# A change to a kernel

A Trainium2 kernel in raw Bass. Each change is traced through the code before it is run; then its result is given, and at the end why.

## The inputs

From the reference program:

~~~python
kernel_name = 'mk_flamingo_gated_d1_seqx_r2_8cf811'
~~~

The reference program's inputs, by name, type and shape:

~~~text
x: float32 [2, 2048, 512]
ctx_1024: float32 [2, 77, 512]
mask_BxS_ff1: float32 [2, 2048]
mask_BxS2_ik0: int32 [2, 77]
g_xattn: float32 [1]
g_ffn: float32 [1]
L0_xattn_Ws: float32 [512, 512]
L0_xattn_W: float32 [512, 512]
L0_xattn_w: float32 [512, 1]
L0_xattn_b: float32 [1, 512]
L0_xattn_Wcw: float32 [1, 512]
L0_xattn_bcw: float32 [1]
L0_xattn_Wcb: float32 [1, 512]
L0_xattn_bcb: float32 [1]
L0_ffn_clip_x: float32 [1]
L0_ffn_clip_down: float32 [1]
L0_ffn_w_gate: float32 [1408, 512]
L0_ffn_w_up: float32 [1408, 512]
L0_ffn_w_down: float32 [512, 1408]
~~~

## The kernel

This version passes the check below. Parts that the changes do not touch are left out, as marked.

~~~python
import concourse.bass as bass
from concourse import mybir
from contextlib import ExitStack
def flamingo_gated_block(nc, x, ctx_in, q_mask, g_xattn, g_ffn, Ws, W, w, b, Wcw, bcw, Wcb, bcb,
                         clip_x, clip_down, w_gate, w_up, w_down, out, h_spill):
    f32 = mybir.dt.float32
    bf16 = mybir.dt.bfloat16
    i32 = mybir.dt.int32
    ALU = mybir.AluOpType
    ACT = mybir.ActivationFunctionType
    AX = mybir.AxisListType.X
    B, S, D = x.shape
    T = ctx_in.shape[1]
    I = w_gate.shape[0]
    P = 128
    TILES = B * S // P
    BT = S // P
    EC = D // P
    IC = I // P
    RB = B * S // 512
    BTL = 4
    SLOTS = 6
    SPILLED = RB - SLOTS
    NEG = -1e30
    PAD = -3e38
    EPS = 1e-5
    QMAX = 127.0
    MAGIC = 12582912.0
    PIECES = B * EC * T
    PER_B = EC * T
    UNIT, NSLOT = 3, 3
    RING = UNIT * NSLOT
    NUNIT = -(-PIECES // UNIT)
    EARLY = 2 * UNIT
    KG = -(-T // 32)
# ... lines 36 to 41 left out
    with stack:
        def sb(name, shape, dt=f32):
            return stack.enter_context(nc.sbuf_tensor(name, shape, dt))
        def sem(name):
            return stack.enter_context(nc.semaphore(name))
# ... lines 47 to 64 left out
        FIT = EC * I // D
        def x_first(i):
            return early[:, i * D:(i + 1) * D] if i < FIT else late[:, (i - FIT) * D:(i - FIT + 1) * D]
        aux = sb("aux", [P, 7680])
        w_sb = aux[:, 0:2048].rearrange("p (k e) -> p k e", k=EC)
        xs = aux[:, 2048:4096].rearrange("p (s c) -> p s c", s=4)
        wstage = aux[:, 4096:4096 + I]
        wq_sb = aux[:, 5504:5504 + I // 2].bitcast(bf16)
        txtT = aux[:, 4096:4096 + EC * B * T].rearrange("p (k n) -> p k n", k=EC)
        wcb_bc = aux[:, 4736:4736 + 2 * EC * P].rearrange("p (c k m) -> p c k m", c=2, k=EC)
        prod = aux[:, 6272:6272 + 2 * Q4 * KG * 32].rearrange("p (c t n) -> p c t n", c=2, t=Q4)
        sd_bc = aux[:, 4096:4608].rearrange("p (k c) -> p k c", k=EC)
# ... lines 77 to 84 left out
        ident = sb("ident", [P, P])
        identb = sb("identb", [P, P], bf16)
        bcast = sb("bcast", [P, P])
        atxt = sb("atxt", [P, EC, B * T])
        crow = sb("crow", [P, 2, B, KG * 32])
        wslide = sb("wslide", [P, EC, 63])
        rows16 = sb("rows16", [4 * EC, P])
# ... lines 92 to 102 left out
        rstd = sb("rstd", [P, TILES])
        ta = sb("ta", [P, TILES])
        tb = sb("tb", [P, TILES])
        mxn = sb("mxn", [P, TILES])
        mstd = sb("mstd", [P, TILES])
        smx = sb("smx", [P, Q4, Q4])
        block_sums = sb("block_sums", [P, 3, Q4])
        soft = sb("soft", [P, 3, TILES])
        num, den = soft[:, 0:2, :], soft[:, 2, :]
        gate_ws = sb("gate_ws", [P, 2, TILES])
        resA = sb("resA", [P, TILES])
        resB = sb("resB", [P, TILES])
        alpha = sb("alpha", [P, TILES])
        beta = sb("beta", [P, TILES])
        gmax = sb("gmax", [P, 4])
        wsc = sb("wsc", [P, 4])
        sgu = sb("sgu", [P, IC, 2])
        sgux = sb("sgux", [P, IC, 2])
        sd = sb("sd", [P, EC])
        hm = sb("hm", [P, RB * IC])
        ps = stack.enter_context(nc.psum_tensor("ps", [P, 8 * 512], f32))
        def bank(k):
            return ps[:, k * 512:(k + 1) * 512]
        def bankb(k):
            return bank(k).bitcast(bf16)
        TB, FB, WB, AB, SOFTB = (3, 4), (5, 6), (7, 4), (2, 0, 1, 7), (3, 4, 5, 6)
        y_ready = sem("y_ready")
        out_stored = [sem(f"out_stored{k}") for k in range(3)]
        x_in = [sem(f"x_in{k}") for k in range(BT // 2)]
        xs_in = [sem(f"xs_in{k}") for k in range(4)]
        w_in = [sem(f"w_in{k}") for k in range(2)]
        ws_in = [sem(f"ws_in{k}") for k in range(2)]
        text_in = sem("text_in")
        wq_ready = sem("wq_ready")
        wt_in = sem("wt_in")
        alpha_ready = sem("alpha_ready")
        xu_ready = sem("xu_ready")
        xt_in = [sem(f"xt_in{k}") for k in range(3)]
        h_ready = sem("h_ready")
        h_stored = [sem(f"h_stored{k}") for k in range(SPILLED)]
        x1_ready = sem("x1_ready")
        hq_low = sem("hq_low")
        hq_ready = sem("hq_ready")
        h_loaded = [sem(f"h_loaded{k}") for k in range(SPILLED)]
        cols_in = sem("cols_in")
        cols_transposed = sem("cols_transposed")
        cols_ready = sem("cols_ready")
        pool_step = sem("pool_step")
        consts_ready = sem("consts_ready")
        wslide_ready = sem("wslide_ready")
        scal_in = sem("scal_in")
        mask_in = sem("mask_in")
# ... lines 155 to 158 left out
        projected = sem("projected")
        xnT_ready = sem("xnT_ready")
        feat_ready = sem("feat_ready")
        max_ready = sem("max_ready")
# ... lines 163 to 179 left out
        xn_ready = sem("xn_ready")
        wc_spread = sem("wc_spread")
        txt_transposed = sem("txt_transposed")
        txt_copied = sem("txt_copied")
        txt_projected = sem("txt_projected")
        atxt_ready = sem("atxt_ready")
        crow_projected = sem("crow_projected")
        crow_ready = sem("crow_ready")
        rho_copied = sem("rho_copied")
        rho_transposed = sem("rho_transposed")
        smx_ready = sem("smx_ready")
        soft_step = sem("soft_step")
        wt_step = sem("wt_step")
        wq_transposed = sem("wq_transposed")
        wq_copied = sem("wq_copied")
        mstd_step = sem("mstd_step")
        sd_spread = sem("sd_spread")
        max_spread = sem("max_spread")
        max_transposed = sem("max_transposed")
        sd_transposed = sem("sd_transposed")
        scol_ready = sem("scol_ready")
        down_done = sem("down_done")
        block = stack.enter_context(nc.Block())
        order2 = list(range(SPILLED, RB)) + list(range(SPILLED))
        slot2 = [rb % SLOTS for rb in range(SPILLED, RB)] + [SPILLED % SLOTS + k for k in range(SPILLED)]
        cuts = ((0, 3), (3, 6), (6, 9), (9, IC))
        NC = len(cuts)
        LAG = RING + 1
        MAX0_AT = {8 + 2 * i: i for i in range(BT)}
        STATS_AT = {84 + 4 * i: i for i in range(BT)}
        CHAIN_AT = 150
        NORM_AT = {172 + 7 * i: i for i in range(BT)}
        MAX1_AT = {at + 2: i for at, i in NORM_AT.items()}
        COPY_AT = {at + LAG: i for at, i in NORM_AT.items()}
        FEAT_AT = {}
        for ph in range(1, B * EC):
            first = (ph - 1) * T
            turns = {3: (2, 4, 14, 16), 4: (14, 16, 30, 58)}.get(ph, (24, 26, 38, 40))
            for part in range(Q4):
                FEAT_AT[first + turns[part]] = (ph, part)
        FEAT_COPY_AT = {at + LAG: f for at, f in FEAT_AT.items()}
        JOBS = [("gu", i) for i in range(IC)] + [("d", i) for i in range(EC)]
        NJOB = len(JOBS)
        QUANT_AT = dict(zip((50, 64, 80, 96, 112, 128, 200, 220, 262, 365, 378, 400, 445, 475, 522), range(NJOB)))
        WT_AT = {at + 1: j for at, j in QUANT_AT.items()}
        WCOPY_AT = {at + 1 + LAG: j for at, j in QUANT_AT.items()}
        WT_BYTES = [16 if kind == "d" else 32 for kind, _ in JOBS]
        RHO_AT = PER_B + RING
        SHIFT_AT = {PER_B + 14 + UNIT * c: c for c in range(Q4)}
        EXP_AFTER = {at // UNIT + 2: c for at, c in SHIFT_AT.items()}
        SUMS_AT = {at + 24: c for at, c in SHIFT_AT.items()}
        MSTD_AT, SD_AT = 530, 545
        def store_out(sp, n):
            rb, j = order2[n // 4], n % 4
            sp.wait_ge(y_ready, n + 1)
            sp.dma_start(out_rows[(4 * rb + j) * P:(4 * rb + j + 1) * P, :], y[:, n % 3, :])\
              .then_inc(out_stored[n % 3], 16)
        @block.sync
        def _(sp):
            def x_pair(g):
                for i in (2 * g, 2 * g + 1):
                    sp.dma_start(x_first(i), x_rows[i * P:(i + 1) * P, :]).then_inc(x_in[g], 16)
            def text_weights(part, cols):
                sp.dma_start(ws_sb[:, :, cols], Ws.rearrange("(k p) e -> p k e", p=P)[:, :, cols]).then_inc(ws_in[part], 16)
            def feat_weights(part, cols):
                sp.dma_start(w_sb[:, :, cols], W.rearrange("(k p) e -> p k e", p=P)[:, :, cols]).then_inc(w_in[part], 16)
            sp.dma_start(rows16[0:EC, :], w.rearrange("(k p) o -> k (p o)", p=P)).then_inc(cols_in, 16)
            for c, src in enumerate((b, Wcw, Wcb)):
                sp.dma_start(rows16[EC * (c + 1):EC * (c + 2), :], src.rearrange("o (k p) -> (o k) p", p=P))\
                  .then_inc(cols_in, 16)
            sp.dma_start(txt, ctx_in.rearrange("b t d -> t b d")).then_inc(text_in, 16)
            x_pair(0)
            x_pair(1)
            text_weights(0, slice(0, P))
            feat_weights(0, slice(0, P))
            for g in range(2, BT // 2):
                x_pair(g)
            text_weights(1, slice(P, D))
            feat_weights(1, slice(P, D))
            def x_again(n):
                i = n % BT
                sp.dma_start(xs[:, i % 4, :], x_rows[(BT + i) * P:(BT + i + 1) * P, :]).then_inc(xs_in[i % 4], 16)
            def weight_in(job):
                kind, row = JOBS[job]
                if kind == "d":
                    sp.dma_start(wstage[:, :], w_down[row * P:(row + 1) * P, :]).then_inc(wt_in, 16)
                else:
                    sp.dma_start(wstage[:, 0:D], w_gate[row * P:(row + 1) * P, :]).then_inc(wt_in, 16)
                    sp.dma_start(wstage[:, D:2 * D], w_up[row * P:(row + 1) * P, :]).then_inc(wt_in, 16)
            for n in range(4):
                x_again(n)
            sp.wait_ge(crow_projected, 1)
            weight_in(0)
            for p in range(PIECES):
                if p in STATS_AT:
                    i = STATS_AT[p]
                    sp.wait_ge(stats_ready, BT + i + 1)
                    x_again(i + 4)
                if p in MAX1_AT and MAX1_AT[p] + 4 < BT:
                    i = MAX1_AT[p]
                    sp.wait_ge(max_ready, i + 1)
                    sp.wait_ge(xn_transposed, BT + i + 1)
                    x_again(i + 4)
                if p in QUANT_AT and QUANT_AT[p] + 1 < NJOB:
                    sp.wait_ge(wq_ready, QUANT_AT[p] + 1)
                    weight_in(QUANT_AT[p] + 1)
            sp.wait_ge(max_ready, BT)
            sp.wait_ge(xn_transposed, TILES)
            for n in range(TILES):
                if n >= 3:
                    sp.wait_ge(xu_ready, n - 2)
                sp.dma_start(xt[:, n % 3, :], x_rows[n * P:(n + 1) * P, :]).then_inc(xt_in[n % 3], 16)
                r, c = n // 4 - 2, n % 4
                if 0 <= r < SPILLED:
                    sp.wait_ge(h_ready, IC * (r + 1))
                    cut = slice(*cuts[c])
                    sp.dma_start(h_spill[r][:, cut, :], h_slots[:, r, cut, :]).then_inc(h_stored[r], 16)
            for n in range(TILES):
                q, j = n // 4, n % 4
                rb = order2[q]
                m = TILES + n
                sp.wait_ge(x1_ready, n - 2) if n >= 3 else sp.wait_ge(xu_ready, TILES - 2 + n)
                sp.dma_start(xt[:, m % 3, :], x_rows[(4 * rb + j) * P:(4 * rb + j + 1) * P, :])\
                  .then_inc(xt_in[m % 3], 16)
# ... lines 304 to 317 left out
        def _(pool):
# ... lines 319 to 323 left out
            pool.wait_ge(pool_step, 3)
            nc.gpsimd.tensor_copy(identb[:, :], ident[:, :]).then_inc(consts_ready, 1)
            nc.gpsimd.memset(crow[:, :, :, :], 0.0).then_inc(consts_ready, 1)
            pool.wait_ge(cols_ready, 1)
            nc.gpsimd.tensor_copy(wslide[:, :, 31:32], wcol.unsqueeze(2)).then_inc(wslide_ready, 1)
            for c, src in enumerate((g_xattn, g_ffn, clip_x, clip_down, bcw, bcb)):
                pool.dma_start(scal[:, c:c + 1], src.partition_broadcast(P)).then_inc(scal_in, 16)
            for part in range(Q4):
                for k in range(KG):
                    n = min(32, T - 32 * k)
                    pool.dma_start(maski[32 * part:32 * part + n, k, :], q_mask[:, 32 * k:32 * k + n].rearrange("b g -> g b"),
                                   allow_slow_non_contiguous=True).then_inc(mask_in, 16)
        @block.scalar
        def _(act):
            def copy_first(i):
                act.wait_ge(xn_transposed, i + 1)
                nc.scalar.activation(xnT[:, :, i * P:(i + 1) * P], bank(TB[i % 2]).rearrange("p (k c) -> p k c", k=EC),
                                     ACT.Identity).then_inc(xnT_ready, 1)
            def copy_feat_first(part):
                act.wait_ge(projected, part + 1)
                nc.scalar.activation(feat[:, 0, part * 512:(part + 1) * 512], bank(FB[part % 2]), ACT.Identity)\
                  .then_inc(feat_ready, 1)
            def early_tanh(part):
                act.wait_ge(feat_ready, part + 1)
                act.wait_ge(atxt_ready, 1)
                cols = slice(part * 512, (part + 1) * 512)
                for t in range(EARLY):
                    last = nc.scalar.activation(ring[:, t, cols], feat[:, 0, cols], ACT.Tanh, bias=atxt[:, 0, t:t + 1])
                    if part == Q4 - 1 and t % UNIT == UNIT - 1:
                        last.then_inc(tanh_done, 1)
# ... lines 354 to 365 left out
            def exp_scores(bt, c):
                act.wait_ge(shifted, Q4 * bt + c + 1)
                nc.scalar.activation(e_sb[:, c, :], e_sb[:, c, :], ACT.Exp).then_inc(exp_done, 1)
            for u in range(EARLY // UNIT, NUNIT):
                n = min(UNIT, PIECES - u * UNIT)
                at = UNIT * (u % NSLOT)
                act.wait_ge(sums_ready, u * UNIT + n - EARLY)
                nc.scalar.activation(ring[:, at:at + n, :], ring[:, at:at + n, :], ACT.Tanh).then_inc(tanh_done, 1)
                if u in EXP_AFTER:
                    exp_scores(0, EXP_AFTER[u])
# ... lines 376 to 384 left out
            def scale_x(n):
                act.wait_ge(xt_in[n % 3], 16 * (n // 3 + 1))
                if n >= 2:
                    act.wait_ge(xq_ready, n - 1)
                nc.scalar.activation(xu[:, n % 2, :], xt[:, n % 3, :], ACT.Identity, bias=beta[:, n:n + 1],
                                     scale=alpha[:, n:n + 1]).then_inc(xu_ready, 1)
            def copy_xqT(n):
                rb, j = n // 4, n % 4
                act.wait_ge(xq_transposed, n + 1)
                if rb >= 2 and j == 0:
                    act.wait_ge(up_done, IC * (rb - 1))
                nc.scalar.activation(xqT[:, rb % 2, :, j * P:(j + 1) * P],
                                     bankb(6 + n % 2)[:, 0:D].rearrange("p (k c) -> p k c", k=EC),
                                     ACT.Identity).then_inc(xqT_ready, 1)
# ... lines 399 to 416 left out
            def scale_h(q, j):
                if q >= SLOTS and j == 0:
                    act.wait_ge(h_loaded[q - SLOTS], 16 * NC)
                part = h_slots[:, slot2[q], :, j * P:(j + 1) * P]
                nc.scalar.activation(part, part, ACT.Copy, scale=gmax[:, 3:4], bias=MAGIC).then_inc(hu_ready, 1)
            def residual(n):
                m = TILES + n
                rb, j = order2[n // 4], n % 4
                g = 4 * rb + j
                act.wait_ge(xt_in[m % 3], 16 * (m // 3 + 1))
                if n >= 4:
                    act.wait_ge(y_ready, n - 3)
                nc.scalar.activation(x1[:, n % 4, :], xt[:, m % 3, :], ACT.Identity, bias=resB[:, g:g + 1],
                                     scale=resA[:, g:g + 1]).then_inc(x1_ready, 1)
# ... lines 431 to 438 left out
        def _(dve):
            steps = [0]
            def link(ins):
                steps[0] += 1
                ins.then_inc(dve_step, 1)
                dve.wait_ge(dve_step, steps[0])
            v = nc.vector
            def move(dst, src):
                return v.tensor_scalar(dst, src, 1.0, None, ALU.mult)
            def chained(lead, ops):
                for k, op in enumerate(ops):
                    if k:
                        dve.wait_ge(dve_chain, lead + k)
                    ins = op()
                    ins.then_inc(dve_chain, 1)
            def rsqrt_ops(o, a, tmp):
                ops = [lambda: v.tensor_scalar(tmp.bitcast(i32), a.bitcast(i32), 1, None, ALU.logical_shift_right),
                       lambda: v.tensor_scalar(o.bitcast(i32), tmp.bitcast(i32), -1.0, float(0x5f3759df),
                                               ALU.mult, ALU.add)]
                for _ in range(3):
                    ops += [lambda: v.tensor_tensor(tmp, o, o, ALU.mult),
                            lambda: v.scalar_tensor_tensor(tmp, tmp, -0.5, a, ALU.mult, ALU.mult),
                            lambda: v.scalar_tensor_tensor(o, tmp, 1.5, o, ALU.add, ALU.mult)]
                return ops
            def mean_rstd_ops(s):
                st, mn, vr, rs, a, c = bn[:, s, :], mean[:, s], var[:, s], rstd[:, s], ta[:, s], tb[:, s]
                return [lambda: v.tensor_tensor(mn, st[:, :, 1], st[:, :, 4], ALU.add),
                        lambda: v.tensor_scalar(mn, mn, 0.5, None, ALU.mult),
                        lambda: v.tensor_tensor(a, st[:, :, 1], st[:, :, 4], ALU.subtract),
                        lambda: v.scalar_tensor_tensor(a, a, 0.25, a, ALU.mult, ALU.mult),
                        lambda: v.tensor_tensor(c, st[:, :, 2], st[:, :, 5], ALU.add),
                        lambda: v.scalar_tensor_tensor(vr, c, 1.0 / D, a, ALU.mult, ALU.add),
                        lambda: v.tensor_scalar(c, vr, EPS, None, ALU.add)] + rsqrt_ops(rs, c, a)
            STAT = 7 + 2 + 3 * 3
            def stats_of(src, i):
                v.bn_stats(bn[:, i, :], src).then_inc(stats_ready, 1)
            def block_stats(first, n, turn):
                dve.wait_ge(stats_ready, first + n)
                chained(STAT * turn, mean_rstd_ops(slice(first, first + n)))
            def normalise(buf, i, turn):
                dve.wait_ge(dve_chain, STAT * (turn + 1))
                v.tensor_scalar(buf, buf, mean[:, i:i + 1], rstd[:, i:i + 1], ALU.subtract, ALU.mult)\
                 .then_inc(xn_ready, 1)
            def row_max(buf, i):
                dve.wait_ge(xn_ready, i + 1)
                return v.tensor_reduce(mxn[:, i:i + 1], buf, AX, ALU.max, apply_absolute_value=True)
            v.memset(negm[:, :, :], PAD)
            dve.wait_ge(cols_transposed, 1)
            v.tensor_copy(cols16[:, :, :], bank(7)[:, 0:4 * EC].rearrange("p (c k) -> p c k", c=4))\
             .then_inc(cols_ready, 1)
            dve.wait_ge(txt_transposed, 1)
            v.tensor_copy(txtT[:, 0:2, :], bank(0)[:, 0:2 * B * T].rearrange("p (k n) -> p k n", k=2))
            v.tensor_copy(txtT[:, 2:4, :], bank(1)[:, 0:2 * B * T].rearrange("p (k n) -> p k n", k=2))\
             .then_inc(txt_copied, 1)
            def first_stats(g0, g1, turn):
                for g in range(g0, g1):
                    dve.wait_ge(x_in[g], 32)
                    for i in (2 * g, 2 * g + 1):
                        stats_of(x_first(i), i)
                block_stats(2 * g0, 2 * (g1 - g0), turn)
                for i in range(2 * g0, 2 * g1):
                    normalise(x_first(i), i, turn)
            def text_bias(e):
                dve.wait_ge(txt_projected, e + 1)
                v.tensor_scalar(atxt[:, e, :], bank(AB[e])[:, 0:B * T],
                                bcol[:, e:e + 1], None, ALU.add).then_inc(atxt_ready, 1)
            first_stats(0, 2, 0)
            first_stats(2, 4, 1)
            text_bias(0)
            first_stats(4, BT // 2, 2)
            dve.wait_ge(cols_ready, 1)
            v.tensor_copy(wcb_bc, cwcol.unsqueeze(3).to_broadcast([P, 2, EC, P])).then_inc(wc_spread, 1)
            dve.wait_ge(mask_in, 16 * Q4 * KG)
            full = T // 32
            v.tensor_scalar(negm[:, 0:full, :], maski[:, 0:full, :], -NEG, NEG, ALU.mult, ALU.add)
            for part in range(Q4):
                rows = slice(32 * part, 32 * part + T - 32 * full)
                v.tensor_scalar(negm[rows, full:KG, :], maski[rows, full:KG, :], -NEG, NEG, ALU.mult, ALU.add)
            for e in range(1, EC):
                text_bias(e)
            dve.wait_ge(crow_projected, 1)
            dve.wait_ge(consts_ready, 2)
            v.tensor_copy(crow[:, :, :, 0:T], bank(TB[0])[:, 0:2 * B * T].rearrange("p (c b t) -> p c b t", c=2, b=B))\
             .then_inc(crow_ready, 1)
            def add_text(p):
                ph, t = p // T, p % T
                bt, e = ph // EC, ph % EC
                if p >= RING:
                    dve.wait_ge(scored, p - RING + 1)
                v.tensor_scalar(ring[:, p % RING, :], feat[:, ph % 2, :], atxt[:, e, bt * T + t:bt * T + t + 1], None,
                                ALU.add).then_inc(sums_ready, 1)
            def copy_xnT(i):
                dve.wait_ge(xn_transposed, BT + i + 1)
                dve.wait_ge(projected, Q4 * EC)
                v.tensor_copy(xnT[:, :, i * P:(i + 1) * P], bank(TB[i % 2]).rearrange("p (k c) -> p k c", k=EC))\
                 .then_inc(xnT_ready, 1)
            def copy_feat(ph, part):
                n = Q4 * ph + part
                dve.wait_ge(projected, n + 1)
                move(feat[:, ph % 2, part * 512:(part + 1) * 512], bank(FB[n % 2])).then_inc(feat_ready, 1)
            def soft_rho(bt):
                dve.wait_ge(scored, PER_B * (bt + 1))
                for k in range(KG):
                    v.tensor_scalar(rho_sb[:, k, :], bank(k), negm[:, k, bt:bt + 1], None, ALU.add).then_inc(rho_copied, 1)
            def by_tile(t):
                return t.rearrange("p (k r g) -> p r k g", k=KG, r=Q4)
            def soft_shift(bt, c):
                n = Q4 * bt + c
                dve.wait_ge(rho_transposed, n + 1)
                scores = by_tile(bank(SOFTB[c])[:, 0:KG * P])
                v.tensor_reduce(smx[:, c, :], scores, mybir.AxisListType.XY, ALU.max).then_inc(smx_ready, 1)
                dve.wait_ge(smx_ready, n + 1)
                v.tensor_tensor(e_sb[:, c, :].rearrange("p (r k g) -> p r k g", r=Q4, k=KG), scores,
                                smx[:, c, :].unsqueeze(2).unsqueeze(3).to_broadcast([P, Q4, KG, 32]),
                                ALU.subtract).then_inc(shifted, 1)
            def soft_sums(bt, c):
                n = Q4 * bt + c
                dve.wait_ge(exp_done, n + 1)
                e3 = e_sb[:, c, :].rearrange("p (r t) -> p r t", r=Q4)
                cr = crow[:, :, bt, :]
                v.tensor_tensor(prod, e3.unsqueeze(1).to_broadcast([P, 2, Q4, KG * 32]),
                                cr.unsqueeze(2).to_broadcast([P, 2, Q4, KG * 32]), ALU.mult).then_inc(soft_step, 1)
# ... lines 561 to 565 left out
                dve.wait_ge(soft_step, 3 * n + 2)
                tiles = soft[:, :, BT * bt:BT * (bt + 1)].rearrange("p n (r c) -> p n r c", c=Q4)
                move(tiles[:, :, :, c], block_sums[:, :, :]).then_inc(soft_step, 1)
            def quantise_weights(job):
                kind, row = JOBS[job]
                parts, width = (1, I) if kind == "d" else (2, 2 * D)
                lead = 4 * job
                step = width // parts
                whole = wstage[:, 0:width]
                dve.wait_ge(wt_in, sum(WT_BYTES[:job + 1]))
                def scaled():
                    for c in range(parts):
                        part = wstage[:, c * step:(c + 1) * step]
                        last = v.tensor_scalar(part, part, wsc[:, 2 + c:3 + c], MAGIC, ALU.mult, ALU.add)
                    return last
                for k, op in enumerate((
                        lambda: v.tensor_reduce(wsc[:, 0:parts], whole.rearrange("p (c d) -> p c d", c=parts), AX,
                                                ALU.max, apply_absolute_value=True),
                        lambda: v.tensor_scalar(wsc[:, 0:parts], wsc[:, 0:parts], 1.0 / QMAX, None, ALU.mult),
                        lambda: v.reciprocal(wsc[:, 2:2 + parts], wsc[:, 0:parts]),
                        scaled)):
                    if k:
                        dve.wait_ge(wt_step, lead + k)
                    op().then_inc(wt_step, 1)
                dve.wait_ge(wt_step, lead + 4)
                if job:
                    dve.wait_ge(wq_transposed, job)
                v.tensor_scalar(wq_sb[:, 0:width], whole, MAGIC, QMAX, ALU.subtract, ALU.min).then_inc(wq_ready, 1)
                if kind == "d":
                    move(sd[:, row:row + 1], wsc[:, 0:1])
                else:
                    move(sgu[:, row, :], wsc[:, 0:2])
            def copy_weights(job):
                kind, row = JOBS[job]
                cols = slice(row * P, (row + 1) * P)
                dve.wait_ge(wq_transposed, job + 1)
                if kind == "d":
                    move(wd[:, 0:8, cols], bankb(WB[0]).rearrange("p (j c) -> p j c", j=8))
                    move(wd[:, 8:IC, cols], bankb(WB[1])[:, 0:(IC - 8) * P]
                         .rearrange("p (j c) -> p j c", j=IC - 8)).then_inc(wq_copied, 1)
                else:
                    move(wgu8[:, :, cols], bankb(WB[0]).rearrange("p (j c) -> p j c", j=2 * EC)).then_inc(wq_copied, 1)
            for p in range(EARLY, PIECES):
                if p in MAX0_AT:
                    i = MAX0_AT[p]
                    row_max(x_first(i), i)
                if p in STATS_AT:
                    i = STATS_AT[p]
                    dve.wait_ge(xs_in[i % 4], 16 * (i // 4 + 1))
                    stats_of(xs[:, i % 4, :], BT + i)
                if p == CHAIN_AT:
                    block_stats(BT, BT, 3)
                if p in COPY_AT:
                    copy_xnT(COPY_AT[p])
                if p in NORM_AT:
                    i = NORM_AT[p]
                    dve.wait_ge(xs_in[i % 4], 16 * (BT // 4 + i // 4 + 1))
                    normalise(xs[:, i % 4, :], BT + i, 3)
                if p in MAX1_AT:
                    i = MAX1_AT[p]
                    row_max(xs[:, i % 4, :], BT + i).then_inc(max_ready, 1)
                if p in FEAT_COPY_AT:
                    ph, part = FEAT_COPY_AT[p]
                    copy_feat(ph, part)
                if p in WCOPY_AT:
                    copy_weights(WCOPY_AT[p])
                if p in QUANT_AT:
                    quantise_weights(QUANT_AT[p])
                if p == RHO_AT:
                    soft_rho(0)
                if p in SHIFT_AT:
                    soft_shift(0, SHIFT_AT[p])
                if p in SUMS_AT:
                    soft_sums(0, SUMS_AT[p])
                if p == MSTD_AT:
                    v.tensor_scalar(mstd[:, :], var[:, :], EPS, None, ALU.add).then_inc(mstd_step, 1)
                    dve.wait_ge(mstd_step, 1)
                    v.tensor_tensor(mstd[:, :], mstd[:, :], rstd[:, :], ALU.mult).then_inc(mstd_step, 1)
                    dve.wait_ge(mstd_step, 2)
                    v.tensor_tensor(mstd[:, :], mstd[:, :], mxn[:, :], ALU.mult)
                    dve.wait_ge(gates_ready, 1)
                    v.tensor_scalar(sig[:, :], sig[:, :], 1.0, None, ALU.add).then_inc(mstd_step, 1)
                    dve.wait_ge(mstd_step, 3)
                    v.reciprocal(sig[:, :], sig[:, :])
                if p == SD_AT:
                    v.tensor_copy(sd_bc, sd[:, :].unsqueeze(2).to_broadcast([P, EC, P])).then_inc(sd_spread, 1)
                if p == SD_AT + LAG + 1:
                    dve.wait_ge(sd_transposed, 1)
                    v.tensor_copy(scol, bank(TB[0])).then_inc(scol_ready, 1)
                if p % T == 0:
                    dve.wait_ge(feat_ready, Q4 * (p // T + 1))
                if p == EARLY:
                    dve.wait_ge(feat_ready, Q4)
                    dve.wait_ge(atxt_ready, EC)
                add_text(p)
            soft_rho(1)
            for c in range(Q4):
                soft_shift(1, c)
            for c in range(Q4):
                soft_sums(1, c)
            dve.wait_ge(soft_step, 3 * Q4 * B)
            link(v.reciprocal(den[:, :], den[:, :]))
            v.tensor_tensor(num[:, :, :], num[:, :, :], den[:, :].unsqueeze(1).to_broadcast([P, 2, TILES]), ALU.mult)\
             .then_inc(soft_done, 1)
            dve.wait_ge(ws_ready, 1)
            link(v.tensor_tensor(ta[:, :], gate_ws[:, 0, :], rstd[:, :], ALU.mult))
            link(v.tensor_scalar(resA[:, :], ta[:, :], tg[:, 0:1], 1.0, ALU.mult, ALU.add))
            link(v.tensor_tensor(resB[:, :], resA[:, :], resA[:, :], ALU.mult))
            link(v.tensor_tensor(resB[:, :], resB[:, :], var[:, :], ALU.mult))
            link(v.tensor_scalar(resB[:, :], resB[:, :], EPS, None, ALU.add))
            for op in rsqrt_ops(alpha[:, :], resB[:, :], tb[:, :]):
                link(op())
            link(v.tensor_tensor(alpha[:, :], alpha[:, :], resA[:, :], ALU.mult))
            link(v.tensor_tensor(tb[:, :], mstd[:, :], alpha[:, :], ALU.mult))
            def scale_of(src, c, turn):
                link(v.tensor_reduce(gmax[:, 0:1], src, AX, ALU.max, apply_absolute_value=True))
                v.tensor_copy(bcast[:, :], gmax[:, 0:1].to_broadcast([P, P])).then_inc(max_spread, 1)
                dve.wait_ge(max_transposed, turn)
                link(v.tensor_reduce(gmax[:, 1:2], bank(6)[:, 0:P], AX, ALU.max))
                link(v.tensor_scalar(gmax[:, 2:3], gmax[:, 1:2], sig[:, c:c + 1], 1.0 / QMAX, ALU.mult, ALU.mult))
                link(v.reciprocal(gmax[:, 3:4], gmax[:, 2:3]))
# ... lines 687 to 690 left out
            def quantise_x(n):
                dve.wait_ge(xu_ready, n + 1)
                link(v.tensor_scalar(xu[:, n % 2, :], xu[:, n % 2, :], MAGIC, MAGIC + QMAX, ALU.add, ALU.min))
                if n >= 2:
                    dve.wait_ge(xq_transposed, n - 1)
                v.tensor_scalar(xq[:, n % 2, :], xu[:, n % 2, :], MAGIC - QMAX - 1.0, MAGIC, ALU.max, ALU.subtract)\
                 .then_inc(xq_ready, 1)
# ... lines 698 to 702 left out
            for rb in range(RB):
                for i in range(IC):
# ... lines 705 to 714 left out
                    v.tensor_reduce(hm[:, m:m + 1], h_slots[:, rb % SLOTS, i, :], AX, ALU.max,
                                    apply_absolute_value=True).then_inc(dve_step, 1)
                    steps[0] += 1
            dve.wait_ge(dve_step, steps[0])
# ... lines 719 to 721 left out
            def clip_low(q, j):
                rows = slice(j * P, (j + 1) * P)
                dve.wait_ge(hu_ready, 4 * q + j + 1)
                if q >= 2:
                    dve.wait_ge(down_done, 4 * (q - 2) + j + 1)
                v.tensor_scalar(hq[:, q % 2, :, rows], h_slots[:, slot2[q], :, rows], MAGIC - QMAX - 1.0, MAGIC,
                                ALU.max, ALU.subtract).then_inc(hq_low, 1)
            def clip_high(q, j):
                rows = slice(j * P, (j + 1) * P)
                dve.wait_ge(hq_low, 4 * q + j + 1)
                v.tensor_scalar(hq[:, q % 2, :, rows], hq[:, q % 2, :, rows], QMAX, None, ALU.min)\
                 .then_inc(hq_ready, 1)
            for j in range(4):
# ... lines 735 to 749 left out
                    v.tensor_tensor(y[:, n % 3, :], y[:, n % 3, :], x1[:, n % 4, :], ALU.add).then_inc(y_ready, 1)
        @block.tensor
        def _(pe):
            mm = nc.tensor.matmul
            def transpose_rows(buf, i):
                pe.wait_ge(xn_ready, i + 1)
                if i >= 2:
                    pe.wait_ge(xnT_ready, i - 1)
                for k in range(EC):
                    last = nc.tensor.transpose(bank(TB[i % 2])[:, k * P:(k + 1) * P], buf[:, k * P:(k + 1) * P], ident[:, :])
                last.then_inc(xn_transposed, 1)
            def project(ph, part):
                n, e = Q4 * ph + part, ph % EC
                pe.wait_ge(xnT_ready, BT * (ph // EC) + 4 * (part + 1))
                if n >= 2:
                    pe.wait_ge(feat_ready, n - 1)
                for k in range(EC):
                    last = mm(bank(FB[n % 2]), w_sb[:, k, e * P:(e + 1) * P], xnT[:, k, part * 512:(part + 1) * 512],
                              start=(k == 0), stop=(k == EC - 1))
                last.then_inc(projected, 1)
            def project_text(e):
                for k in range(EC):
                    last = mm(bank(AB[e])[:, 0:B * T], ws_sb[:, k, e * P:(e + 1) * P],
                              txtT[:, k, :], start=(k == 0), stop=(k == EC - 1))
                last.then_inc(txt_projected, 1)
            pe.wait_ge(consts_ready, 1)
            pe.wait_ge(cols_in, 64)
            nc.tensor.transpose(bank(7)[:, 0:4 * EC], rows16[:, :], ident[0:4 * EC, 0:4 * EC])\
              .then_inc(cols_transposed, 1)
            pe.wait_ge(text_in, 16)
            for k in range(EC):
                for bt in range(B):
                    col = (k % 2) * B * T + bt * T
                    last = nc.tensor.transpose(bank(k // 2)[:, col:col + T], txt[:, bt, k * P:(k + 1) * P],
                                               ident[0:T, 0:T])
            last.then_inc(txt_transposed, 1)
            for i in range(4):
                transpose_rows(x_first(i), i)
            pe.wait_ge(w_in[0], 16)
            project(0, 0)
            pe.wait_ge(txt_copied, 1)
            pe.wait_ge(ws_in[0], 16)
            project_text(0)
            for part in range(1, Q4):
                for i in range(4 * part, 4 * part + 4):
                    transpose_rows(x_first(i), i)
                project(0, part)
            pe.wait_ge(atxt_ready, 1)
            pe.wait_ge(ws_in[1], 16)
            for e in range(1, EC):
                project_text(e)
            pe.wait_ge(wc_spread, 1)
            pe.wait_ge(xnT_ready, BT)
            for c in range(2):
                for k in range(EC):
                    last = mm(bank(TB[0])[:, c * B * T:(c + 1) * B * T], wcb_bc[:, c, k, :], txtT[:, k, :],
                              start=(k == 0), stop=(k == EC - 1))
            last.then_inc(crow_projected, 1)
            pe.wait_ge(wslide_ready, 1)
            pe.wait_ge(atxt_ready, EC)
            pe.wait_ge(w_in[1], 16)
            def score(p):
                e, t = p // T % EC, p % T
                k, g = t // 32, t % 32
                if p % UNIT == 0:
                    pe.wait_ge(tanh_done, p // UNIT + 1)
                for part in range(Q4):
                    last = mm(bank(k)[32 * part:32 * part + 32, :], wslide[:, e, 31 - g:63 - g],
                              ring[:, p % RING, part * 512:(part + 1) * 512], start=(e == 0 and g == 0), stop=True,
                              skip_group_check=True)
                last.then_inc(scored, 1)
            def transpose_scores(bt, c):
                for k in range(KG):
                    last = nc.tensor.transpose(bank(SOFTB[c])[:, k * P:(k + 1) * P], rho_sb[:, k, c * P:(c + 1) * P],
                                               ident[:, :])
                last.then_inc(rho_transposed, 1)
            def transpose_weights(job):
                kind, _ = JOBS[job]
                pe.wait_ge(wq_ready, job + 1)
                if job:
                    pe.wait_ge(wq_copied, job)
                if kind == "d":
                    chunks = [(c // 8, (c % 8) * P, c * P) for c in range(IC)]
                else:
                    chunks = [(0, (2 * k + g) * P, g * D + k * P) for k in range(EC) for g in range(2)]
                for bk, col, src in chunks:
                    last = nc.tensor.transpose(bankb(WB[bk])[:, col:col + P], wq_sb[:, src:src + P], identb[:, :])
                last.then_inc(wq_transposed, 1)
            for p in range(PIECES):
                if p in NORM_AT:
                    if NORM_AT[p] == 0:
                        pe.wait_ge(crow_ready, 1)
                    transpose_rows(xs[:, NORM_AT[p] % 4, :], BT + NORM_AT[p])
                if p in FEAT_AT:
                    ph, part = FEAT_AT[p]
                    if ph == EC + 1 and part == 0:
                        pe.wait_ge(shifted, Q4)
                    project(ph, part)
                if p in WT_AT:
                    transpose_weights(WT_AT[p])
                if p == SD_AT + 1:
                    pe.wait_ge(sd_spread, 1)
                    for j in range(EC):
                        last = nc.tensor.transpose(bank(TB[0])[:, j * P:(j + 1) * P], sd_bc[:, j, :], ident[:, :])
                    last.then_inc(sd_transposed, 1)
                if p == PER_B:
                    pe.wait_ge(rho_copied, KG)
                if PER_B < p <= PER_B + Q4:
                    transpose_scores(0, p - PER_B - 1)
                score(p)
            pe.wait_ge(scol_ready, 1)
            pe.wait_ge(wq_copied, NJOB)
            pe.wait_ge(feat_ready, Q4 * B * EC)
            pe.wait_ge(rho_copied, 2 * KG)
            for c in range(Q4):
                transpose_scores(1, c)
            pe.wait_ge(max_spread, 1)
            nc.tensor.transpose(bank(6)[:, 0:P], bcast[:, :], ident[:, :]).then_inc(max_transposed, 1)
            FIRST_STEPS = 3
            def transpose_xq(n):
                pe.wait_ge(xq_ready, n + 1)
                if n >= 2:
                    pe.wait_ge(xqT_ready, n - 1)
                for k in range(EC):
                    last = nc.tensor.transpose(bankb(6 + n % 2)[:, k * P:(k + 1) * P],
                                               xq[:, n % 2, k * P:(k + 1) * P], identb[:, :])
                last.then_inc(xq_transposed, 1)
            pe.wait_ge(alpha_ready, 1)
            pe.wait_ge(wq_copied, IC + EC)
            def first_rows(t):
                pe.wait_ge(xqT_ready, t + 1)
                cols = slice(t * P, (t + 1) * P)
                for i in range(FIRST_STEPS):
                    for g in range(2):
                        for k in range(EC):
                            last = mm(bank(3 * g + i)[:, cols], wgu8[:, 2 * k + g, i * P:(i + 1) * P],
                                      xqT[:, 0, k, cols], start=(k == 0), stop=(k == EC - 1))
                        if t == BTL - 1:
                            last.then_inc(up_done if g else gate_done, 1)
            pe.wait_ge(scol_ready, 1)
            transpose_xq(0)
# ... lines 891 to 894 left out
            for rb in range(RB):
                pe.wait_ge(xqT_ready, 4 * (rb + 1))
                for i in range(FIRST_STEPS if rb == 0 else 0, IC):
                    m = rb * IC + i
                    for g in range(2):
                        if m >= 3:
                            pe.wait_ge(silu_done if g == 0 else h_ready, m - 2)
                        for k in range(EC):
                            last = mm(bank(3 * g + m % 3), wgu8[:, 2 * k + g, i * P:(i + 1) * P],
                                      xqT[:, rb % 2, k, :], start=(k == 0), stop=(k == EC - 1))
                        last.then_inc(up_done if g else gate_done, 1)
                    turns = (4, 5, 7, 9) if rb == 0 else (2, 4, 6, 8)
                    if rb + 1 < RB and i in turns:
                        transpose_xq(4 * (rb + 1) + turns.index(i))
# ... lines 909 to 911 left out
            for q in range(RB):
                for j in range(4):
# ... lines 914 to 917 left out
                    for i in range(IC):
                        last = mm(bank(n % 6), hq[:, q % 2, i, j * P:(j + 1) * P], wd[:, i, :],
                                  start=(i == 0), stop=(i == IC - 1))
                    last.then_inc(down_done, 1)
_INS = ['x', 'ctx_1024', 'mask_BxS2_ik0', 'g_xattn', 'g_ffn', 'L0_xattn_Ws', 'L0_xattn_W', 'L0_xattn_w',
        'L0_xattn_b', 'L0_xattn_Wcw', 'L0_xattn_bcw', 'L0_xattn_Wcb', 'L0_xattn_bcb', 'L0_ffn_clip_x',
        'L0_ffn_clip_down', 'L0_ffn_w_gate', 'L0_ffn_w_up', 'L0_ffn_w_down']
def kernel(**inputs):
# ... lines 926 to 931 left out
    for name in _INS:
        a = _np.ascontiguousarray(inputs[name])
        arrays[f"in_{name}_dram"] = a
        args.append(nc.dram_tensor(f"in_{name}_dram", a.shape, _mybir.dt.from_np(a.dtype), kind="ExternalInput").ap())
    shape = arrays["in_x_dram"].shape
    out = nc.dram_tensor("out_0_dram", shape, _mybir.dt.float32, kind="ExternalOutput").ap()
    ffn = arrays["in_L0_ffn_w_gate_dram"].shape[0]
    spill = nc.dram_tensor("hidden_spill", (2, 128, ffn // 128, 512), _mybir.dt.float32, kind="Internal").ap()
# ... lines 940 to 943 left out
~~~

## The check

Each version is built for the chip and then run in the instruction-level simulator with its race detector on. The run must end, and the outputs must be finite and agree with the reference within bounds. A version can fail by a data race, a semaphore race, a deadlock, NaN or inf, wrong values, a read of memory that it has not written, or a refusal by the build. The simulator fills memory that was never written with NaN and refuses most reads of bytes that still belong to an earlier tile. The race detector takes semaphore waits and drains, with what follows from them, as order. Queue order serves between TensorE's matmuls and transposes, except in the row-tile case below; on another engine it does not order a compute instruction's write after an earlier compute instruction's read, whatever the distance. It also counts as data races, when nothing orders them, two engines on one PSUM bank and 32-partition quadrant, reads included; two matmuls from different row tiles of one tiling mode into one bank and quadrant; and two Pool instructions in which different Q7 cores both read or both write the same 16 partitions, the cores being counted from each operand's start partition. A wait on an engine's compute instruction covers its earlier compute instructions. Most reads of SBUF or PSUM bytes last written under another tensor's name are refused, padding included.

## Change 1, to the kernel above

~~~diff
--- before.py
+++ after.py
@@ -125,7 +125,7 @@
             return ps[:, k * 512:(k + 1) * 512]
         def bankb(k):
             return bank(k).bitcast(bf16)
-        TB, FB, WB, AB, SOFTB = (3, 4), (5, 6), (7, 4), (2, 0, 1, 7), (3, 4, 5, 6)
+        TB, FB, WB, AB, SOFTB = (3, 4), (5, 6), (7, 4), (2, 7, 7, 7), (3, 4, 5, 6)
         y_ready = sem("y_ready")
         out_stored = [sem(f"out_stored{k}") for k in range(3)]
         x_in = [sem(f"x_in{k}") for k in range(BT // 2)]
@@ -205,7 +205,10 @@
         cuts = ((0, 3), (3, 6), (6, 9), (9, IC))
         NC = len(cuts)
         LAG = RING + 1
-        MAX0_AT = {8 + 2 * i: i for i in range(BT)}
+        MAX0_AT = {12 + 2 * i: i for i in range(BT)}
+        TEXT_AT = {2 + 12 * (e - 1): e for e in range(1, EC)}
+        BIAS_AT = {at + LAG: e for at, e in TEXT_AT.items()}
+        CROW_AT = 8
         STATS_AT = {84 + 4 * i: i for i in range(BT)}
         CHAIN_AT = 150
         NORM_AT = {172 + 7 * i: i for i in range(BT)}
@@ -269,6 +272,7 @@
             for n in range(4):
                 x_again(n)
             sp.wait_ge(crow_projected, 1)
+            sp.wait_ge(txt_projected, EC)
             weight_in(0)
             for p in range(PIECES):
                 if p in STATS_AT:
@@ -486,10 +490,6 @@
             dve.wait_ge(cols_transposed, 1)
             v.tensor_copy(cols16[:, :, :], bank(7)[:, 0:4 * EC].rearrange("p (c k) -> p c k", c=4))\
              .then_inc(cols_ready, 1)
-            dve.wait_ge(txt_transposed, 1)
-            v.tensor_copy(txtT[:, 0:2, :], bank(0)[:, 0:2 * B * T].rearrange("p (k n) -> p k n", k=2))
-            v.tensor_copy(txtT[:, 2:4, :], bank(1)[:, 0:2 * B * T].rearrange("p (k n) -> p k n", k=2))\
-             .then_inc(txt_copied, 1)
             def first_stats(g0, g1, turn):
                 for g in range(g0, g1):
                     dve.wait_ge(x_in[g], 32)
@@ -503,6 +503,10 @@
                 v.tensor_scalar(atxt[:, e, :], bank(AB[e])[:, 0:B * T],
                                 bcol[:, e:e + 1], None, ALU.add).then_inc(atxt_ready, 1)
             first_stats(0, 2, 0)
+            dve.wait_ge(txt_transposed, 1)
+            v.tensor_copy(txtT[:, 0:2, :], bank(0)[:, 0:2 * B * T].rearrange("p (k n) -> p k n", k=2))
+            v.tensor_copy(txtT[:, 2:4, :], bank(1)[:, 0:2 * B * T].rearrange("p (k n) -> p k n", k=2))\
+             .then_inc(txt_copied, 1)
             first_stats(2, 4, 1)
             text_bias(0)
             first_stats(4, BT // 2, 2)
@@ -514,12 +518,7 @@
             for part in range(Q4):
                 rows = slice(32 * part, 32 * part + T - 32 * full)
                 v.tensor_scalar(negm[rows, full:KG, :], maski[rows, full:KG, :], -NEG, NEG, ALU.mult, ALU.add)
-            for e in range(1, EC):
-                text_bias(e)
-            dve.wait_ge(crow_projected, 1)
             dve.wait_ge(consts_ready, 2)
-            v.tensor_copy(crow[:, :, :, 0:T], bank(TB[0])[:, 0:2 * B * T].rearrange("p (c b t) -> p c b t", c=2, b=B))\
-             .then_inc(crow_ready, 1)
             def add_text(p):
                 ph, t = p // T, p % T
                 bt, e = ph // EC, ph % EC
@@ -606,6 +605,12 @@
                 else:
                     move(wgu8[:, :, cols], bankb(WB[0]).rearrange("p (j c) -> p j c", j=2 * EC)).then_inc(wq_copied, 1)
             for p in range(EARLY, PIECES):
+                if p in BIAS_AT:
+                    text_bias(BIAS_AT[p])
+                if p == CROW_AT + LAG:
+                    dve.wait_ge(crow_projected, 1)
+                    v.tensor_copy(crow[:, :, :, 0:T], bank(TB[0])[:, 0:2 * B * T].rearrange("p (c b t) -> p c b t", c=2, b=B))\
+                     .then_inc(crow_ready, 1)
                 if p in MAX0_AT:
                     i = MAX0_AT[p]
                     row_max(x_first(i), i)
@@ -654,9 +659,10 @@
                     v.tensor_copy(scol, bank(TB[0])).then_inc(scol_ready, 1)
                 if p % T == 0:
                     dve.wait_ge(feat_ready, Q4 * (p // T + 1))
+                    dve.wait_ge(atxt_ready, min(p // T, EC - 1) + 1)
                 if p == EARLY:
                     dve.wait_ge(feat_ready, Q4)
-                    dve.wait_ge(atxt_ready, EC)
+                    dve.wait_ge(atxt_ready, 1)
                 add_text(p)
             soft_rho(1)
             for c in range(Q4):
@@ -772,6 +778,9 @@
                     last = mm(bank(AB[e])[:, 0:B * T], ws_sb[:, k, e * P:(e + 1) * P],
                               txtT[:, k, :], start=(k == 0), stop=(k == EC - 1))
                 last.then_inc(txt_projected, 1)
+            def keep_warm(n):
+                for _ in range(n):
+                    mm(bank(WB[0])[:, 0:P], identb[:, :], identb[:, :], start=True, stop=True)
             pe.wait_ge(consts_ready, 1)
             pe.wait_ge(cols_in, 64)
             nc.tensor.transpose(bank(7)[:, 0:4 * EC], rows16[:, :], ident[0:4 * EC, 0:4 * EC])\
@@ -783,31 +792,24 @@
                     last = nc.tensor.transpose(bank(k // 2)[:, col:col + T], txt[:, bt, k * P:(k + 1) * P],
                                                ident[0:T, 0:T])
             last.then_inc(txt_transposed, 1)
+            pe.wait_ge(cols_ready, 1)
+            keep_warm(60)
             for i in range(4):
                 transpose_rows(x_first(i), i)
-            pe.wait_ge(w_in[0], 16)
-            project(0, 0)
             pe.wait_ge(txt_copied, 1)
             pe.wait_ge(ws_in[0], 16)
             project_text(0)
+            pe.wait_ge(w_in[0], 16)
+            project(0, 0)
+            keep_warm(24)
             for part in range(1, Q4):
                 for i in range(4 * part, 4 * part + 4):
                     transpose_rows(x_first(i), i)
                 project(0, part)
+                if part == 1:
+                    keep_warm(16)
+            pe.wait_ge(wslide_ready, 1)
             pe.wait_ge(atxt_ready, 1)
-            pe.wait_ge(ws_in[1], 16)
-            for e in range(1, EC):
-                project_text(e)
-            pe.wait_ge(wc_spread, 1)
-            pe.wait_ge(xnT_ready, BT)
-            for c in range(2):
-                for k in range(EC):
-                    last = mm(bank(TB[0])[:, c * B * T:(c + 1) * B * T], wcb_bc[:, c, k, :], txtT[:, k, :],
-                              start=(k == 0), stop=(k == EC - 1))
-            last.then_inc(crow_projected, 1)
-            pe.wait_ge(wslide_ready, 1)
-            pe.wait_ge(atxt_ready, EC)
-            pe.wait_ge(w_in[1], 16)
             def score(p):
                 e, t = p // T % EC, p % T
                 k, g = t // 32, t % 32
@@ -828,6 +830,8 @@
                 pe.wait_ge(wq_ready, job + 1)
                 if job:
                     pe.wait_ge(wq_copied, job)
+                else:
+                    pe.wait_ge(atxt_ready, EC)
                 if kind == "d":
                     chunks = [(c // 8, (c % 8) * P, c * P) for c in range(IC)]
                 else:
@@ -836,6 +840,19 @@
                     last = nc.tensor.transpose(bankb(WB[bk])[:, col:col + P], wq_sb[:, src:src + P], identb[:, :])
                 last.then_inc(wq_transposed, 1)
             for p in range(PIECES):
+                if p in TEXT_AT:
+                    pe.wait_ge(ws_in[1], 16)
+                    pe.wait_ge(atxt_ready, TEXT_AT[p])
+                    project_text(TEXT_AT[p])
+                if p == CROW_AT:
+                    pe.wait_ge(wc_spread, 1)
+                    pe.wait_ge(w_in[1], 16)
+                    pe.wait_ge(xnT_ready, BT)
+                    for c in range(2):
+                        for k in range(EC):
+                            last = mm(bank(TB[0])[:, c * B * T:(c + 1) * B * T], wcb_bc[:, c, k, :], txtT[:, k, :],
+                                      start=(k == 0), stop=(k == EC - 1))
+                    last.then_inc(crow_projected, 1)
                 if p in NORM_AT:
                     if NORM_AT[p] == 0:
                         pe.wait_ge(crow_ready, 1)
~~~

### Trace

1. Hunks, in order.
 - `AB` becomes (2, 7, 7, 7).
 - `MAX0_AT` starts at 12; `TEXT_AT`, `BIAS_AT`, `CROW_AT` are new.
 - sync waits `txt_projected` >= EC before `weight_in(0)`.
 - DVE copies `txtT` after `first_stats(0, 2, 0)`.
 - Text biases 1..3 and the `crow` copy move into the DVE piece loop; the `atxt_ready` waits change.
 - PE gains `keep_warm` (bank 7, `identb`) and a `cols_ready` wait; `project_text(0)` precedes `project(0, 0)`.
 - The remaining text projections, the crow projection and the `w_in[1]` wait move into PE's piece loop.
 - `transpose_weights` of job 0 waits `atxt_ready` >= EC.

2. Sizes. `QUANT_AT`'s zip has 15 entries and `x` tiles fit EC = 4, B = 2, Q4 = 4, BT = 16, IC = 11. The room 4096..4736 for `txtT` gives T <= 80, so KG is at most 3 and scores use at most banks 0, 1, 2. LAG = 10. `TEXT_AT` = {2:1, 14:2, 26:3}, `BIAS_AT` = {12:1, 24:2, 36:3}; the crow projection is at PE piece 8 and its copy at DVE piece 18.

3. Bank 7 under `keep_warm`. Can the 60 matmuls meet the DVE read of the column transpose? `v.tensor_copy(cols16..., bank(7)...)` increments `cols_ready`, and PE now has `pe.wait_ge(cols_ready, 1)` first. That wait also completes the 16-row transpose. The 24 and 16 later ones meet no reader: `text_bias(0)` reads bank 2, and bank 7 is first read again at DVE piece 12.

4. `identb` is now read far earlier. Its writer is `tensor_copy(identb...)`, the first increment of `consts_ready`; `crow`'s memset is the second, as DVE's wait for 2 shows. PE's `consts_ready` >= 1 therefore stands for the `identb` copy. Operands are bf16 from SBUF on 128 partitions, the output is fp32, 128 columns in one bank: legal by the Trainium skill's PSUM page.

5. Text chain through bank 7. PE piece 2: wait `atxt_ready` >= 1, write bank 7, `txt_projected` = 2. DVE piece 12: wait 2, read, `atxt_ready` = 2. PE piece 14: wait 2 before overwriting. DVE piece 24 raises it to 3; PE piece 26 waits 3; DVE piece 36 raises it to 4. Bank 7's next writer is `transpose_weights(0)` at piece 51, which waits for EC = 4. Every read is thus closed before the next write.

6. Could these waits form a cycle? DVE at piece 12 has issued sums 6..11; PE's piece 2 needs only `tanh_done` 1 from the early part, with `ws_in[1]` from a DMA issued without a wait. PE piece 14 comes after scores 12 and 13, which need unit 4 (pieces 12..14). DVE runs its bias at 12, then `add_text(14)`, which waits `scored` >= 6: PE can reach that. For piece 26, DVE's bias at 24 needs only PE piece 14. DVE's bias at 36 needs PE piece 26, whose unit 24..26 was summed. No cycle.

7. Crow projection. PE piece 8 waits `wc_spread`, `w_in[1]`, `xnT_ready` >= 16, so ACT has read bank 3 for tile 14. DVE piece 18 waits `crow_projected`; the sum of piece 17 needed `scored` >= 9, so PE has issued it. The next write into bank 3 is `transpose_rows` at piece 172, behind `pe.wait_ge(crow_ready, 1)`. The removed wait on `w_in[1]` still precedes the first `project` of phase 1 at piece 24; `project(0, ·)` reads only columns 0..127, covered by `w_in[0]`.

8. Staging in `aux`. `wstage` starts at 4096, over `txtT` and `wcb_bc`. Could `weight_in(0)` overwrite `txtT` before text projections 2 and 3 read it? The new `sp.wait_ge(txt_projected, EC)` follows `crow_projected`, so all reads of both are complete. `wq_sb` overlaps the tail of `wcb_bc`, but its write waits `wt_in`, hence that same DMA. The DMA is issued after PE piece 26 and needed at DVE piece 50; nothing on the way to piece 26 needs it.

9. Read after write of `atxt`. Row 0 is waited at piece 6 with `atxt_ready` 1. At piece T the wait is min(1, 3) + 1 = 2, at 2T 3, at 3T 4, and beyond that 4 again. Each row is written by piece 36, before T (KG and the padding put T above 64). ACT's early tanh reads row 0 only, while later biases write other rows.

10. Scores against text banks. Score 0 writes bank 0; the `txtT` reads of banks 0 and 1 end at `txt_copied`, which PE waits for. Bank 2 carries `text_bias(0)`, closed by `pe.wait_ge(atxt_ready, 1)` before the loop. Banks 0 and 1 no longer carry text projections at all.

11. Moved DVE work. The `txtT` copies now follow `first_stats(0, 2, 0)`, which depends only on x DMAs; PE transposes tiles 0..3 from those results, then waits `txt_copied`. `text_bias(0)` comes after `first_stats(2, 4, 1)` and needs `project_text(0)`, which PE issues before `project(0, 0)`. `bcol` is in place because PE waited `cols_ready` before that.

12. `row_max` of the first half now ends at piece 42 instead of 38. The first weight copy into SBUF is at piece 61 and waits `wq_transposed`, which follows `wq_ready` of DVE piece 50; that covers the earlier reads. The `crow` copy keeps `consts_ready` >= 2 ahead of it. Its readers in `soft_sums` wait `exp_done`, which follows later DVE work.

13. One residue: where `ws_sb`, `txt`, `early` and `late` are placed is left out. `ws_sb` is now read until PE piece 26; if it lay over `feat[:, 1]` or ring slots 6..8, that would race, but no printed line shows such an overlay. ACT's order in lines 354 to 365 is also left out.

14. Weighing: no fault followed from the printed lines. The riskiest new access is the reuse of bank 7 by three text projections, warm-up matmuls and weight transposes; it is closed by `pe.wait_ge(atxt_ready, TEXT_AT[p])` and, for job 0, `pe.wait_ge(atxt_ready, EC)`. The forecast is a pass, with the unseen placement of `ws_sb` as the remaining doubt.

Verdict before the run: it passes the check (chance of passing: 84 in 100).

### Result

The version passed the check. It also gave the right result on a Trainium2 chip.

## Why change 1 passed

A near version failed with a data race:

~~~text
RaceCondition: Single-core race (core 0)
READ(aux) without proper synchronization with prior op WRITE(aux) that updates w_in1 to 16, but this READ only waited on w_in1 >= 0. The prior op is SDMA packets on HWDGE queue of SP (qSPDynamicHW) engines 0,1,2,3,4,5,6,7,8,9,10,11,12,13,14,15 (#24 on engine 0).
Prior Instruction I-76 :  SP DMACopy out=[dt.float32@aux_set+128:[[7680, 128], [512, 4], [1, 384]]] in=[dt.float32@in_L0_xattn_W_dram_set+128:[[512, 128], [65536, 4], [1, 384]]] queue=qSPDynamicHW mode=Copy oob_is_err=True cce_op=AluOpType.bypass single_packet=False ant_dge_precooked=True  update:S[w_in1]+=16
[cut]
~~~

From that version to this one:

~~~diff
--- before.py
+++ after.py
@@ -847,4 +847,5 @@
                 if p == CROW_AT:
                     pe.wait_ge(wc_spread, 1)
+                    pe.wait_ge(w_in[1], 16)
                     pe.wait_ge(xnT_ready, BT)
                     for c in range(2):
@@ -856,5 +857,4 @@
                     if NORM_AT[p] == 0:
                         pe.wait_ge(crow_ready, 1)
-                        pe.wait_ge(w_in[1], 16)
                     transpose_rows(xs[:, NORM_AT[p] % 4, :], BT + NORM_AT[p])
                 if p in FEAT_AT:
~~~

The easiest place to break was the wait for the second part of `W`. Before the change PE ran `pe.wait_ge(w_in[1], 16)` ahead of the piece loop; the change takes it out there, while `project(1, 0)` stays in the loop.

For phase 1, `first` is 0 and the turns are (24, 26, 38, 40), so `project(1, 0)` runs at piece 24 and reads `w_sb` columns 128 to 255. Those belong to the 384 columns that the DMA in the message writes from offset 128. `project(0, part)` needs only columns 0 to 127, covered by `w_in[0]`.

In this version the wait stands in the block `if p == CROW_AT:`, at piece 8, before piece 24. The near version had it under `NORM_AT[p] == 0`, at piece 172. Its message says the read of `aux` "only waited on w_in1 >= 0" after I-76. The message does not print the reader; likely it is a matmul of `project(1, 0)`, the first PE read of those columns.

The deciding rule is the DMA page's: only the full semaphore count means that the data has landed, so the reader needs that wait before it. The message applies the same order. The near version on a chip: not run. The passing version gave the right result on one.

The trace in hindsight. The forecast was right. Step 7 decided it: the removed `w_in[1]` wait "still precedes the first `project` of phase 1 at piece 24", with columns 0 to 127 left to `w_in[0]`. Step 14 ranked bank 7 as the riskiest access instead; that chain is closed as steps 3 and 5 say, but the near version broke at step 7's place. Steps 13 and 14 left the placement of `ws_sb` open because those lines are left out; the pass shows no race there in the simulated run. ACT's left-out lines 354 to 365 were likewise not judged, and no failure showed there.

To carry over. When a change moves waits and work from before a loop into its iterations, compute the iteration of each moved wait and of the first read of that DMA's bytes, and check that the wait comes first.
